# A change to a kernel

A Trainium2 kernel in Tile. Each change is traced through the code before it is run; then its result is given, and at the end why.

## The inputs

The reference program's inputs, by name, type and shape:

~~~text
x: float32 [4, 512, 512]
ctx_2048: float32 [4, 512, 512]
g_xattn: float32 [2]
g_ffn: float32 [2]
L0_xattn_w: float32 [512]
L0_xattn_u: float32 [512]
L0_ffn_w1: float32 [2048, 512]
L0_ffn_w2: float32 [2048, 512]
L0_ffn_w3: float32 [512, 2048]
L1_xattn_wq: float32 [512, 512]
L1_xattn_bq: float32 [512]
L1_xattn_wkv: float32 [1024, 512]
L1_xattn_bkv: float32 [1024]
L1_xattn_wp: float32 [512, 512]
L1_xattn_bp: float32 [512]
L1_ffn_gamma: float32 [512]
L1_ffn_W: float32 [512, 512]
~~~

## The kernel

This version passes the check below. Parts that the changes do not touch are left out, as marked.

~~~python
import math
from itertools import groupby
from contextlib import ExitStack
import concourse.bass as bass
import concourse.tile as tile
from concourse import mybir
from concourse.masks import make_identity
from concourse._compat import with_exitstack
F32 = mybir.dt.float32
F32R = mybir.dt.float32r
BF16 = mybir.dt.bfloat16
I8 = mybir.dt.int8
I32 = mybir.dt.int32
AF = mybir.ActivationFunctionType
ALU = mybir.AluOpType
AX = mybir.AxisListType
PSUM = bass.MemoryType.PSUM
DRAM = bass.MemoryType.DRAM
P = 128
MAGIC = 12582912.0
LN_EPS = 1e-5
RMS_EPS = 1e-6
NEG_INF = -1e38
# ... lines 24 to 45 left out
):
    nc = tc.nc
    NB, T, D = x.shape
    FF = w1.shape[0]
    NT, NC, NF = T // P, D // P, FF // D
    NH, DH = 16, 32
    NP = NH // 2
    QSCALE = 1.0 / math.sqrt(DH)
    GS = 64
    ROWS = 3
    NG = D // GS
    cp = ctx.enter_context(tc.tile_pool(name="const", bufs=1))
    st = ctx.enter_context(tc.tile_pool(name="state", bufs=4))
    sm = ctx.enter_context(tc.tile_pool(name="small", bufs=4))
    ring = ctx.enter_context(tc.tile_pool(name="ring", bufs=5))
    ff = ctx.enter_context(tc.tile_pool(name="ffn", bufs=2))
    wk = ctx.enter_context(tc.tile_pool(name="wkv", bufs=1))
    psum = {}
    dr = ctx.enter_context(tc.tile_pool(name="scratch", bufs=1, space=DRAM))
    ident = cp.tile([P, P], F32, name="ident")
    make_identity(nc, ident)
    identb = cp.tile([P, P], BF16, name="identb")
    nc.vector.tensor_copy(identb, ident)
    ones = cp.tile([P, P], F32, name="ones")
    nc.gpsimd.memset(ones, 1.0)
    comb = cp.tile([P, 2, DH], F32, name="comb")
# ... lines 72 to 78 left out
    magic = cp.tile([P, 2], F32, name="magic")
    nc.gpsimd.memset(magic[:, 0:1], MAGIC)
    nc.gpsimd.memset(magic[:, 1:2], -MAGIC)
    wqT = cp.tile([P, NC, D], BF16, name="wqT")
    wpT = cp.tile([P, NC, D], BF16, name="wpT")
    wfT = cp.tile([P, NC, D], BF16, name="wfT")
    gates = cp.tile([P, 4], F32, name="gates")
    wc = cp.tile([P, NC], F32, name="wc")
    uc = cp.tile([P, NC], F32, name="uc")
    wcn = cp.tile([P, NC], F32, name="wcn")
    ucn = cp.tile([P, NC], F32, name="ucn")
    bqc = cp.tile([P, NC], F32, name="bqc")
    bp_b = cp.tile([P, D], F32, name="bp_b")
    gamma_b = cp.tile([P, D], F32, name="gamma_b")
    sq = cp.tile([P, NC], F32, name="sq")
    swp_b = cp.tile([P, D], F32, name="swp_b")
    coef = cp.tile([P, 4], F32, name="coef")
    wD = [[dr.tile([P, NC, D], F32, name=f"wD{m}_{f}") for f in range(NF)] for m in range(3)]
    cD = [dr.tile([P, NC, T], F32, name=f"cD{b}") for b in range(NB)]
    kD = [[dr.tile([2, P, T], F32, name=f"kD{b}_{g}") for g in range(NC)] for b in range(NB)]
    vD = [dr.tile([P, NT, D], F32, name=f"vD{b}") for b in range(NB)]
    qD = [[dr.tile([2, P, T], F32, name=f"qD{b}_{g}") for g in range(NC)] for b in range(NB)]
    def psum_tile(name, tag, dtype=F32):
        pool, bufs = psum["now"]
        return pool.tile([P, D], dtype, name=name, tag=tag, bufs=bufs[tag])
    def bank(name, dtype=F32):
        return psum_tile(name, "m", dtype)
    def behind(ins, other):
        tc.add_manual_dep(
            ins.ins,
            other.ins.name,
            mybir.DependencyInfo(
                mybir.DependencyClass.NoSync, mybir.DependencyReason.DATA
            ),
        )
    turn = {"on": True}
    def in_turn(ins):
        if "on" in turn:
            if "ahead" in turn:
                behind(ins, turn["ahead"])
            turn["last"] = ins
        return ins
    def next_turn():
        if "last" in turn:
            turn["ahead"] = turn["last"]
    def matmul(*args, **kwargs):
        return in_turn(nc.tensor.matmul(*args, **kwargs))
    def transpose(*args):
        return in_turn(nc.tensor.transpose(*args))
    def blocks(a):
        return a.rearrange("p (c q) -> p c q", q=P)
    def bcast(row):
        return row.unsqueeze(0).to_broadcast([P, row.shape[0]])
    def columns(row):
        return row.rearrange("(c p) -> p c", p=P)
    def rsqrt(v, n):
        half = sm.tile([P, n], I32, name="rs_half", tag="rs_half")
        nc.vector.tensor_scalar(half, v.bitcast(I32), 1, None, ALU.logical_shift_right)
        y = sm.tile([P, n], F32, name="rs_y", tag="rs_y")
# ... lines 138 to 140 left out
        for _ in range(3):
            t = sm.tile([P, n], F32, name="rs_t", tag="rs_t")
            nc.vector.scalar_tensor_tensor(t, y, -0.5, v, ALU.mult, ALU.mult)
            nc.vector.tensor_tensor(t, t, y, ALU.mult)
            y2 = sm.tile([P, n], F32, name="rs_y", tag="rs_y")
# ... lines 146 to 148 left out
    def rsqrt_aside(v, n):
        half = sm.tile([P, n], I32, name="rs_half", tag="rs_half")
        nc.vector.tensor_scalar(half, v.bitcast(I32), 1, None, ALU.logical_shift_right)
        y = sm.tile([P, n], F32, name="rs_y", tag="rs_y")
# ... lines 153 to 155 left out
        for _ in range(3):
            t = sm.tile([P, n], F32, name="rs_t", tag="rs_t")
# ... lines 158 to 160 left out
            y2 = sm.tile([P, n], F32, name="rs_y", tag="rs_y")
# ... lines 162 to 164 left out
    def layernorm(xb, rms=False, tiles=range(NT), pinned=False):
        n = len(tiles)
        mv = sm.tile([P, n, 2], F32, name="mv", tag="mv")
        for i, t in enumerate(tiles):
            s6 = sm.tile([P, 6], F32, name="s6", tag="s6")
# ... lines 170 to 173 left out
        v = sm.tile([P, n], F32, name="ln_v", tag="ln_v")
# ... lines 175 to 180 left out
        r = sm.tile([P, 2, n], F32, name="ln_r", tag="ln_r", bufs=6)
# ... lines 182 to 184 left out
    def centred(dst, xb, r, t):
        nc.scalar.activation(dst, xb[:, t, :], AF.Identity, bias=r[t][1], scale=r[t][0])
    def centred_aside(dst, xb, r, t):
        nc.gpsimd.tensor_scalar(dst, xb[:, t, :], r[t][0], r[t][1], ALU.mult, ALU.add)
    def absmax(dst, src):
        nc.vector.tensor_reduce(dst, src, AX.X, ALU.max, apply_absolute_value=True)
    def quantise(dst, src, rscale, lo, hi=127.0):
        nc.vector.tensor_scalar(src, src, rscale, hi, ALU.mult, ALU.min)
        nc.vector.tensor_scalar(src, src, lo, MAGIC, ALU.max, ALU.add)
        nc.vector.tensor_scalar(dst, src, MAGIC, None, ALU.subtract)
    def int8_scale(s, r, amax):
        nc.vector.tensor_scalar(s, amax, 1.0 / 127.0, 1e-8, ALU.mult, ALU.max)
        nc.vector.reciprocal(r, s)
    def rounded(src, r):
        nc.scalar.activation(src, src, AF.Identity, bias=magic[:, 0:1], scale=r)
    def transposed_rows(dst, src):
        pt = bank("qr_ps")
        for c in range(NC):
            transpose(pt[:, c * P : (c + 1) * P], src[:, c * P : (c + 1) * P], ident)
        nc.scalar.activation(dst, blocks(pt), AF.Identity, bias=magic[:, 1:2])
    def in_steps(chains, delay):
        ahead = []
        for j, chain in enumerate(chains):
            lag = delay * j if isinstance(delay, int) else delay[j]
            ahead += [(k + lag, -j, chain) for k in range(10)]
        for _, group in groupby(sorted(ahead, key=lambda a: a[:2]), key=lambda a: a[0]):
            went = False
            for _, _, chain in group:
                went = next(chain, None) is not None or went
                next_turn()
            if went:
                yield
    def split(half, src, bias):
        nc.scalar.activation(half[:, 0, :], src, AF.Identity, bias=bias)
        nc.vector.scalar_tensor_tensor(
            half[:, 1, :], src, bias, half[:, 0, :].bitcast(F32), ALU.add, ALU.subtract
        )
    def vectors():
        for i, g in enumerate((g_xattn, g_ffn)):
            nc.sync.dma_start(out=gates[:, 2 * i : 2 * i + 2], in_=bcast(g))
        nc.scalar.activation(gates, gates, AF.Tanh)
        with nc.allow_non_contiguous_dma(reason="a few short vectors, once"):
            nc.sync.dma_start(out=wc, in_=columns(wkv_w))
            nc.sync.dma_start(out=uc, in_=columns(wkv_u))
            nc.sync.dma_start(out=bqc, in_=columns(bq))
        nc.vector.tensor_scalar(bqc, bqc, QSCALE, None, ALU.mult)
        nc.vector.tensor_scalar(wcn, wc, -1.0, None, ALU.mult)
        nc.vector.tensor_scalar(ucn, uc, -1.0, None, ALU.mult)
    class Weights:
        def __init__(self, pool):
            self.pool = pool
            self.raw, self.sign, self.wT, self.ints = {}, {}, {}, {}
            self.asum = cp.tile([P, 3, NF, NC], F32, name="asum")
            self.sp = cp.tile([P, NC], F32, name="sp")
        def load(self, key, src):
            wn = self.pool.tile([P, NC, D], F32, name="wn", tag="wn", bufs=2)
            nc.sync.dma_start(out=wn, in_=src.rearrange("(j p) c -> p j c", p=P))
            self.raw[key] = wn
# ... lines 243 to 255 left out
        def fetch(self, m, f):
            cut = slice(f * D, (f + 1) * D)
            self.load((m, f), (w1[cut, :], w2[cut, :], w3[:, cut])[m])
        def magnitudes(self, m, f, after=None):
            wn = self.raw.pop((m, f))
            for j in range(NC):
                ins = nc.scalar.activation(
                    wn[:, j, :],
                    wn[:, j, :],
                    AF.Abs,
                    accum_out=self.asum[:, m, f, j : j + 1],
                )
                if after is not None:
                    behind(ins, after)
        def signs(self, m, f, sums=True):
            sg = self.pool.tile([P, NC, D], BF16, name="sg", tag="sg", bufs=2)
            ins = nc.scalar.activation(sg, self.raw[m, f], AF.Sign)
            if f == 0 and m < 2:
                behind(ins, exps[NC - 1])
            self.sign[m, f] = sg
            if sums:
                self.magnitudes(m, f, ins)
            else:
                del self.raw[m, f]
        def turned(self, m, f):
            wT = ring.tile([P, NC, D], F32R, name="wT", tag="w")
            yield from self.transposed(
                self.sign.pop((m, f)), lambda c: wT[:, c, :], m + f if f else None
            )
            nc.sync.dma_start(out=wD[m][f], in_=wT.bitcast(F32))
            self.wT[m, f] = wT
        def mean_abs(self, sums, count):
            tot = bank("tot_ps")[:, 0:1]
            matmul(tot, lhsT=ones, rhs=sums, start=True, stop=True)
            m = sm.tile([P, 1], F32, name="mean", tag="mean")
            nc.vector.tensor_scalar(m, tot, 1.0 / count, None, ALU.mult)
            return m
        def mean(self, m):
            s = sm.tile([P, 1], F32, name="asum1", tag="asum1")
            nc.vector.tensor_reduce(
                s, self.asum[:, m].rearrange("p f j -> p (f j)"), AX.X, ALU.add
            )
            return self.mean_abs(s, FF * D)
        def up_scales(self):
            nc.vector.tensor_scalar(coef[:, 0:1], self.mean(0), 0.5, None, ALU.mult)
            nc.vector.tensor_tensor(coef[:, 1:2], coef[:, 0:1], self.mean(1), ALU.mult)
        def down_scale(self):
            nc.vector.tensor_tensor(coef[:, 2:3], self.mean(2), gates[:, 2:3], ALU.mult)
        def rounded(self, key):
            wn = self.raw.pop(key)
            am = sm.tile([P, NC], F32, name="w_am", tag="w_am")
            absmax(am, wn)
            s = sq if key == "q" else self.sp
            r = sm.tile([P, NC], F32, name="w_r", tag="w_r")
            int8_scale(s, r, am)
            wi = self.pool.tile([P, NC, D], BF16, name="wi", tag="sg", bufs=2)
            for j in range(NC):
                quantise(wi[:, j, :], wn[:, j, :], r[:, j : j + 1], -127.0)
            self.ints[key] = wi
            if key == "q":
                nc.vector.tensor_scalar(sq, sq, QSCALE, None, ALU.mult)
        def ternary_sums(self):
            wn = self.raw["f"]
            part = sm.tile([P, GS], F32, name="w_part", tag="w_part", bufs=1)
            self.fsum = fsum = cp.tile([P, 1], F32, name="fsum")
            pieces = wn.rearrange("p j c -> p (j c)").rearrange("p (a c) -> p a c", a=GS)
            nc.vector.tensor_reduce(part, pieces, AX.X, ALU.add, apply_absolute_value=True)
            nc.vector.tensor_reduce(fsum, part, AX.X, ALU.add)
        def ternary(self):
            wn = self.raw.pop("f")
            mf = self.mean_abs(self.fsum, D * D)
            nc.vector.tensor_scalar(mf, mf, 1e-5, None, ALU.add)
            nc.vector.tensor_scalar(
                coef[:, 3:4], mf, gates[:, 3:4], 1.0 / 127.0, ALU.mult, ALU.mult
            )
            rf = cp.tile([P, 1], F32, name="rf")
            nc.vector.reciprocal(rf, mf)
            wi = self.pool.tile([P, NC, D], BF16, name="wi", tag="sg", bufs=2)
            for j in range(NC):
                quantise(wi[:, j, :], wn[:, j, :], rf, -1.0, 1.0)
            self.ints["f"] = wi
        def ints_turned(self, key):
            dst = {"q": wqT, "p": wpT, "f": wfT}[key]
            yield from self.transposed(self.ints.pop(key), lambda c: dst[:, c, :], 0)
        def output_scales(self):
            pb = bank("pb_ps")
            for j in range(NC):
                full = self.pool.tile([P, P], F32, name="w_full", tag="w_full", bufs=2)
                nc.vector.tensor_copy(full, self.sp[:, j : j + 1].to_broadcast([P, P]))
                transpose(pb[:, j * P : (j + 1) * P], full, ident)
            nc.vector.tensor_scalar(swp_b, pb, gates[:, 1:2], None, ALU.mult)
            nc.sync.dma_start(out=bp_b, in_=bcast(bp))
            nc.vector.tensor_scalar(bp_b, bp_b, gates[:, 1:2], None, ALU.mult)
    class Context:
        def __init__(self, pool):
            self.pool = pool
            self.bkc = pool.tile([P, NC], F32, name="bkc")
            self.bv_b = gamma_b
            self.wkvT = pool.tile([P, NC, 2 * D], F32, name="wkvT")
            self.cT, self.cn, self.raw = {}, {}, []
            self.second = st.tile([P, NC, T], F32, name="cT1", tag="xb")
        def transposed(self, dst, src):
            pt = bank("ct_ps")
            for c in range(NC):
                transpose(pt[:, c * P : (c + 1) * P], src[:, c * P : (c + 1) * P], ident)
            nc.scalar.copy(dst, blocks(pt))
        def fetch(self, b):
            if b < 2:
                cn = [
                    ff.tile([P, 2, D], F32, name="cn", tag=("xp", "hr")[b], bufs=3 - b)
                    for _ in range(2)
                ]
            else:
                whole = self.pool.tile([P, NC, D], F32, name="cn", tag="wn", bufs=2)
                cn = [whole[:, 2 * h : 2 * h + 2, :] for h in range(2)]
            rows = cond[b].rearrange("(j p) c -> p j c", p=P)
            for h in range(2):
                nc.sync.dma_start(out=cn[h], in_=rows[:, 2 * h : 2 * h + 2, :])
            self.cn[b] = cn
        def load(self, b):
            if b == 1:
                cT = self.second
            else:
                cT = self.pool.tile([P, NC, T], F32, name=f"cT{b}", tag="cT")
            self.cT[b] = cT
            for t in range(NT):
                self.transposed(cT[:, :, t * P : (t + 1) * P], self.cn[b][t // 2][:, t % 2, :])
            del self.cn[b]
            if b > 1:
                nc.sync.dma_start(out=cD[b], in_=cT)
        def weights(self, i):
            wn = ring.tile([P, NC, D], F32, name="wkv_n", tag="w")
            half = wkv[i * D : (i + 1) * D, :]
            nc.sync.dma_start(out=wn, in_=half.rearrange("(j p) c -> p j c", p=P))
            self.raw.append(wn)
            if i:
                return
            with nc.allow_non_contiguous_dma(reason="a short vector, once"):
                nc.sync.dma_start(out=self.bkc, in_=columns(bkv[0:D]))
            nc.sync.dma_start(out=self.bv_b, in_=bcast(bkv[D : 2 * D]))
        def weights_turned(self, i):
            wn = self.raw[i]
            for j in range(NC):
                at = i * D + j * P
                self.transposed(self.wkvT[:, :, at : at + P], wn[:, j, :])
        def keys_values(self, b, tag):
            cT = self.cT[b]
            store = lambda: None
            for g in range(NC):
                kp = psum_tile("k_ps", tag)
# ... lines 406 to 413 left out
                half = self.pool.tile([P, 2, T], F32R, name="k_half", tag="k_half", bufs=2)
# ... lines 415 to 420 left out
            for t in range(NT):
# ... lines 422 to 430 left out
                V = self.pool.tile([P, D], F32, name="V", tag="k_half", bufs=2)
# ... lines 432 to 436 left out
    def load_batch(b):
        xb = st.tile([P, NT, D], F32, name=f"xb{b}", tag="xb")
        rows = x[b].rearrange("(t p) d -> p t d", p=P)
        if b:
            nc.sync.dma_start(out=xb, in_=rows)
        else:
            for t in range(NT):
                nc.sync.dma_start(out=xb[:, t, :], in_=rows[:, t, :])
        return xb
    exps = {}
    def wkv_layer(b, xb):
        kT = wk.tile([P, NC, T], F32, name=f"wk_k{b}", tag="wk_k")
# ... lines 449 to 453 left out
        for t in range(NT):
            if b or t == 0:
                xn = wk.tile([P, D], F32, name="wk_xn", tag="wk_v")
            else:
                xn = ff.tile([P, D], F32, name="wk_xn", tag="ff_a", bufs=3)
# ... lines 459 to 464 left out
        def chunk(c):
            def row(name):
                if b == 0 and c % 3:
                    return ff.tile([P, T + 1], F32, name=name, tag=(None, "ff_a", "xp")[c % 3], bufs=3)
                return wk.tile([P, T + 1], F32, name=name, tag=name)
            if b > 1:
                v = wk.tile([P, T], F32, name="wk_v", tag="wk_v")
# ... lines 472 to 479 left out
            if b == 0 and c < 3:
                e = ring.tile([P, 4, T], F32, name="wk_e", tag="w")
            else:
                e = wk.tile([P, 4, T], F32, name="wk_e", tag="wk_e")
# ... lines 484 to 536 left out
    def grouped(a):
        return a.rearrange("p (g c) -> p g c", c=GS)
    def quantised(src):
        s = sm.tile([P, NG], F32, name="qg_s", tag="qg_s")
        absmax(s, grouped(src))
        nc.vector.tensor_scalar(s, s, 1e-5, 1.0 / 127.0, ALU.max, ALU.mult)
        r = sm.tile([P, NG], F32, name="qg_r", tag="qg_r")
        nc.vector.reciprocal(r, s)
        qi = ff.tile([P, D], I8, name="qg_i", tag="qg_i", bufs=1)
# ... lines 546 to 548 left out
        qb = ff.tile([P, D], BF16, name="qg_b", tag="qg_b", bufs=1)
# ... lines 550 to 554 left out
    def parts(src, tag, bufs, pool=None):
        pt = bank("tp_ps")
        for c in range(NC):
            transpose(pt[:, c * P : (c + 1) * P], src[:, c * P : (c + 1) * P], ident)
        part = (pool or ff).tile([P, 2, D], F32R, name=tag, tag=tag, bufs=bufs)
        nc.scalar.copy(part[:, 0, :], pt)
        nc.vector.tensor_tensor(
            part[:, 1, :], pt, part[:, 0, :].bitcast(F32), ALU.subtract
        )
        return part
    def ffn_layer(xb, made=None):
# ... lines 566 to 568 left out
        def inputs(t):
            xn = ff.tile([P, D], F32, name="ff_xn", tag="ff_a", bufs=3)
            centred(xn, xb, r, t)
            hidden[t] = quantised(xn)
        def inputs_parts(t):
            last = t == 3 and made
            xparts[t] = parts(hidden.pop(t), "xp", 1 if last else 3, made.pool if last else None)
        def weights(m, f):
            if made:
                wT[m, f] = made.wT.pop((m, f))
            else:
                wT[m, f] = ring.tile([P, NC, D], F32R, name="wT", tag="w")
                nc.sync.dma_start(out=wT[m, f].bitcast(F32), in_=wD[m][f])
# ... lines 582 to 596 left out
        def gate(hp):
            z = ff.tile([P, D], F32, name="ff_z", tag="ff_a", bufs=3)
            nc.scalar.activation(z, hp, AF.Tanh, scale=coef[:, 0:1])
            nc.vector.scalar_tensor_tensor(z, z, 1.0, hp, ALU.add, ALU.mult)
            return z
        def gated(t, f, z, hp):
            nc.vector.scalar_tensor_tensor(z, hp, coef[:, 1:2], z, ALU.mult, ALU.mult)
            hidden[t, f] = quantised(z)
        def gate_parts(t, f):
            hparts[t, f] = parts(hidden.pop((t, f)), "hr", 2)
        def down(t, f):
# ... lines 608 to 612 left out
            for c in range(NC):
                for n in range(2):
                    matmul(
                        acc[t],
                        lhsT=part[:, n, c * P : (c + 1) * P],
                        rhs=wT[2, f][:, c, :],
                        start=(f == 0 and c == 0 and n == 0),
                        stop=(f == NF - 1 and c == NC - 1 and n == 1),
                    )
            if f == NF - 1:
# ... lines 623 to 625 left out
                )
        units = [
            (size * k + i, f) for k in range(NT // size) for f in range(NF) for i in range(size)
        ]
        for t in range(size):
# ... lines 631 to 633 left out
            yield
        for t in range(0 if size < NT else NT, size):
            inputs_parts(t)
            yield
        if not made:
            weights(0, 0)
            weights(1, 0)
        for n in range(len(units) + 2):
            now = n < len(units)
            if now:
                t, f = units[n]
                i = t % size
                if i == min(1, size - 1) and not made:
                    weights(2, f)
                after = units[n + 1] if n + 1 < len(units) else None
                if after and after[1] != f and not made:
                    weights(0, after[1])
                z = gate(up(t, f, 0))
            yield
            if n > 1:
                down(*units[n - 2])
            yield
            if size == NT and n + 1 < NT:
                inputs_parts(n + 1)
                next_turn()
            if now:
                gated(t, f, z, up(t, f, 1))
            if now and after and after[1] != f and not made:
                weights(1, after[1])
            yield
            if 0 < n <= len(units):
                gate_parts(*units[n - 1])
            if now and size < NT:
                next_turn()
                if (t, f) in ((0, 1), (1, 2)):
                    inputs(f + 1)
                elif (t, f) in ((1, 1), (1, 3)):
                    inputs_parts(2 if f == 1 else 3)
            if n < len(units) + 1:
                yield
    whole = {}
    def attention_layer(b, xb, pool, tiles=range(NT)):
        lo, n = tiles[0] * P, len(tiles) * P
        alone = b == NB - 1
        if b not in whole:
            whole[b] = (
                pool.tile([P, NC, T], BF16, name="at_xqT", tag="at_xqT", bufs=1),
                pool.tile([P, T], F32, name="at_sxb", tag="at_sxb", bufs=1),
                pool.tile([P, NT, D], F32, name="at_o", tag="at_o", bufs=1),
            )
        xqT, sxb, o_all = whole[b]
        def row(name, dtype=F32):
            return pool.tile([P, D], dtype, name=name, tag="at_row", bufs=ROWS)
        def prepared(t, r):
            xn = row("at_xn")
            centred_aside(xn, xb, r, t)
            s = sm.tile([P, 2], F32, name="at_s", tag="at_s")
            yield True
            absmax(s[:, 0:1], xn)
            int8_scale(s[:, 0:1], s[:, 1:2], s[:, 0:1])
            rounded(xn, s[:, 1:2])
            full = row("at_full")[:, 0:P]
            nc.gpsimd.tensor_scalar(full, ones, s[:, 0:1], None, ALU.mult)
            yield True
            transposed_rows(xqT[:, :, t * P : (t + 1) * P], xn)
            sp = bank("sx_ps")[:, 0:P]
            transpose(sp, full, ident)
            nc.scalar.copy(sxb[:, t * P : (t + 1) * P], sp)
            nc.gpsimd.tensor_tensor(xb[:, t, :], xb[:, t, :], bp_b, ALU.add)
            yield True
        for t in tiles[::2]:
            r = layernorm(xb, tiles=range(t, t + 2))
            yield from in_steps([prepared(t, r), prepared(t + 1, r)], 1)
        qR, kR, V, PT, sums, made, lanes, out_s = {}, {}, {}, {}, {}, {}, {}, {}
        def rows(a):
            return slice(DH * a, DH * (a + 1))
        def project(g):
            qp = bank("q_ps")[:, 0:n]
            for c in range(NC):
                matmul(
                    qp,
                    lhsT=wqT[:, c, g * P : (g + 1) * P],
                    rhs=xqT[:, c, lo : lo + n],
                    start=(c == 0),
                    stop=(c == NC - 1),
                )
            q = row("at_q")[:, 0:n]
            nc.vector.scalar_tensor_tensor(
                q, qp, sq[:, g : g + 1], sxb[:, lo : lo + n], ALU.mult, ALU.mult
            )
            half = [row("at_half", F32R)[:, 0:n] for _ in range(2)]
            bias = bqc[:, g : g + 1]
            nc.scalar.activation(half[0], q, AF.Identity, bias=bias)
            nc.vector.scalar_tensor_tensor(
                half[1], q, bias, half[0].bitcast(F32), ALU.add, ALU.subtract
            )
            for i in range(2):
                nc.sync.dma_start(out=qD[b][g][i, :, lo : lo + n], in_=half[i].bitcast(F32))
        def stack(dst, src, order):
            for a, i in enumerate(order):
                nc.sync.dma_start(
                    out=dst[rows(a), :, :].bitcast(F32),
                    in_=src[i].rearrange("(j p) t -> p j t", p=DH),
                )
        def pair(p):
            return slice(64 * (p % 2), 64 * (p % 2) + 64)
        def fetch_keys(p):
            resident[:] = resident[-1:] + [p]
            kR[p] = pool.tile([P, 2, T], F32R, name="at_kR", tag="at_kR")
            stack(kR[p], kD[b][p // 2][:, pair(p), :], (0, 1, 0, 1))
        def fetch_queries(k):
            p, h = units[k]
            qR[k] = pool.tile([P, 2, 2 * P], F32R, name="at_qR", tag="at_qR", bufs=3)
            at = lo + 2 * P * h
            stack(qR[k], qD[b][p // 2][:, pair(p), at : at + 2 * P], (0, 0, 1, 1))
        def fetch_values(g):
            V[g] = pool.tile([P, NT, P], F32, name="at_V", tag="at_V")
            nc.sync.dma_start(out=V[g], in_=vD[b][:, :, g * P : (g + 1) * P])
        units = [(p, h) for p in range(NP) for h in range(len(tiles) // 2)]
        if alone:
            units[-8:] = [(p, h) for h in range(2) for p in ((4, 5, 6, 7), (7, 4, 5, 6))[h]]
        resident = []
        def next_keys(k):
            for j in range(k + 1, len(units)):
                p = units[j][0]
                if p not in resident:
                    if resident[0] not in [u[0] for u in units[k + 1 : j]]:
                        fetch_keys(p)
                    return
        def scores(k, i, t):
            p, h = units[k]
            if k not in sums:
                sums[k] = sm.tile([P, 2, 2], F32, name="at_sum", tag="at_sum")
            at = t * P
            sp = psum_tile("s_ps", "hp")
            matmul(
                sp, lhsT=qR[k][:, i, at : at + P], rhs=kR[p][:, i, :], start=True, stop=True
            )
            nm = sm.tile([P, 1], F32, name="at_nm", tag="at_nm", bufs=8)
            nc.vector.tensor_reduce(nm, sp, AX.X, ALU.max, negate=True)
            lanes[k, i, t] = pool.tile([P, T], F32, name="at_P", tag="at_P", bufs=6)
            nc.scalar.activation(
                lanes[k, i, t],
                sp,
                AF.Exp,
                bias=nm,
                accum_out=sums[k][:, t, i : i + 1],
            )
        def turned(k, i, t):
            if k not in PT:
                PT[k] = pool.tile([P, 2, NT, 2 * P], F32, name="at_PT", tag="at_PT", bufs=1)
            w = lanes.pop((k, i, t))
            pt = psum_tile("pt_ps", "acc" if alone else "m")
            for m in range(NT):
                transpose(pt[:, m * P : (m + 1) * P], w[:, m * P : (m + 1) * P], ident)
            dst = PT[k][:, i, :, t * P : (t + 1) * P]
            if alone and i:
                made[k] = nc.vector.tensor_copy(dst, blocks(pt))
            else:
                made[k] = nc.scalar.copy(dst, blocks(pt))
        def values(k):
            p, h = units[k]
            acc = bank("o_ps")[:, 0 : 2 * P]
            for m in range(2):
                for i in range(2):
                    for a in range(2):
                        mm = matmul(
                            acc[rows(2 * i + a), :],
                            lhsT=V[p // 2][:, 2 * a + m, rows(2 * (p % 2) + i)],
                            rhs=PT[k][:, i, 2 * a + m, :],
                            start=(m == 0),
# ... lines 805 to 808 left out
            out_s[k] = pool.tile([P, 2 * P], F32, name="at_os", tag="at_os", bufs=1)
            nc.scalar.copy(out_s[k], acc)
        def collect(k):
            p, h = units[k]
            os = out_s.pop(k)
            pt = bank("ot_ps")[:, 0:P]
            for t in range(2):
                matmul(
                    pt[:, t * 64 : (t + 1) * 64],
                    lhsT=os[:, t * P : (t + 1) * P],
                    rhs=comb.rearrange("p i d -> p (i d)"),
                    start=True,
                    stop=True,
                )
            rt = sm.tile([P, 2, 2], F32, name="at_rt", tag="at_rt")
            nc.vector.reciprocal(rt, sums.pop(k))
            at = tiles[0] + 2 * h
            nc.vector.tensor_tensor(
                o_all[:, at : at + 2, p * 64 : p * 64 + 64].rearrange(
                    "p t (i d) -> p t i d", d=DH
                ),
                pt.rearrange("p (t i d) -> p t i d", i=2, d=DH),
                rt.unsqueeze(3).to_broadcast([P, 2, 2, DH]),
                ALU.mult,
            )
        project(0)
        fetch_keys(0)
        fetch_values(0)
        fetch_queries(0)
        yield
        project(1)
        fetch_queries(1)
        yield
        def project_out(t):
            s = sm.tile([P, 2], F32, name="at_s", tag="at_s")
            o = o_all[:, t, :]
            absmax(s[:, 0:1], o)
            int8_scale(s[:, 0:1], s[:, 1:2], s[:, 0:1])
            rounded(o, s[:, 1:2])
            yield True
            oqT = pool.tile([P, NC, P], BF16, name="at_oqT", tag="at_oqT")
            transposed_rows(oqT, o)
            yield True
            pp = bank("p_ps")
            for c in range(NC):
                matmul(
                    pp, lhsT=oqT[:, c, :], rhs=wpT[:, c, :], start=(c == 0), stop=(c == NC - 1)
                )
            y = row("at_y")
            nc.vector.scalar_tensor_tensor(y, pp, s[:, 0:1], swp_b, ALU.mult, ALU.mult)
            (nc.vector if alone else nc.gpsimd).tensor_tensor(
                xb[:, t, :], xb[:, t, :], y, ALU.add
            )
            yield True
        def together(chains):
            for _ in chains[0]:
                for chain in chains[1:]:
                    next(chain, None)
                next_turn()
                yield True
        def end(ts):
            yield from together([project_out(t) for t in ts])
            means, scale = statistics(xb, ts)
            yield from together([ternary(b, xb, pool, t, means, scale) for t in ts])
        ahead, behind_it = end((0, 1)), end((2, 3))
        def aside(k, i):
            for _ in range({(-3, 1): 1, (-2, 1): 1, (-1, 0): 2}.get((k - len(units), i), 0)):
                if alone:
                    next_turn()
                    next(ahead)
        for k in range(len(units) + 2):
            now, before = k < len(units), 0 < k <= len(units)
            for i in range(2):
                if now:
                    scores(k, i, 0)
            yield
            if k > 1:
                values(k - 2)
            next_turn()
            for i in range(2):
                if before:
                    turned(k - 1, i, 0)
            aside(k, 0)
            yield
            for i in range(2):
                if now:
                    scores(k, i, 1)
            yield
            for i in range(2):
                if before:
                    turned(k - 1, i, 1)
            next_turn()
            if k > 1:
                collect(k - 2)
            if now:
                p, h = units[k]
                next_keys(k)
                if h == 0 and p % 2 == 0 and p // 2 + 2 < NC:
                    next_turn()
                    project(p // 2 + 2)
                if p % 2 and h == (0 if alone else 1) and p // 2 + 1 < NC:
                    fetch_values(p // 2 + 1)
                if k + 2 < len(units):
                    fetch_queries(k + 2)
            aside(k, 1)
            yield
        if alone:
            for one in (ahead, behind_it, ahead):
                next_turn()
                next(one)
                yield
            yield from behind_it
        else:
            yield from in_steps([project_out(t) for t in tiles], 1)
    def statistics(xb, tiles):
        n = len(tiles)
        mv = sm.tile([P, n, 2], F32, name="mv", tag="mv")
        for i, t in enumerate(tiles):
            s6 = sm.tile([P, 6], F32, name="s6", tag="s6")
            nc.vector.bn_stats(s6, xb[:, t, :])
            nc.vector.bn_aggr(mv[:, i, :], s6)
        v = sm.tile([P, n], F32, name="ln_v", tag="ln_v")
        nc.vector.tensor_scalar(v, mv[:, :, 1], LN_EPS, RMS_EPS, ALU.add, ALU.mult)
        nc.vector.tensor_tensor(v, v, mv[:, :, 1], ALU.add)
        y = rsqrt_aside(v, n)
        m = sm.tile([P, n], F32, name="ln_m", tag="ln_m")
        nc.vector.tensor_scalar(m, mv[:, :, 0], -1.0, None, ALU.mult)
        at = {t: slice(i, i + 1) for i, t in enumerate(tiles)}
        return {t: m[:, at[t]] for t in tiles}, {t: y[:, at[t]] for t in tiles}
    def ternary(b, xb, pool, t, r, scale=None):
        last = b == NB - 1
        xn = pool.tile([P, D], F32, name="tf_xn", tag="at_row", bufs=ROWS)
        s = sm.tile([P, 3], F32, name="tf_s", tag="tf_s")
        if last:
            nc.vector.scalar_tensor_tensor(
                xn, xb[:, t, :], r[t], gamma_b, ALU.add, ALU.mult
            )
            absmax(s[:, 0:1], xn)
            nc.vector.tensor_scalar(s[:, 0:1], s[:, 0:1], scale[t], 1e-5, ALU.mult, ALU.add)
        else:
            centred_aside(xn, xb, r, t)
            nc.gpsimd.tensor_tensor(xn, xn, gamma_b, ALU.mult)
            yield True
            absmax(s[:, 0:1], xn)
            nc.vector.tensor_scalar(s[:, 0:1], s[:, 0:1], 1e-5, None, ALU.add)
        nc.vector.reciprocal(s[:, 1:2], s[:, 0:1])
        if last:
            nc.vector.tensor_scalar(
                s[:, 1:2], s[:, 1:2], scale[t], 127.0, ALU.mult, ALU.mult
            )
        else:
            nc.vector.tensor_scalar(s[:, 1:2], s[:, 1:2], 127.0, None, ALU.mult)
        nc.vector.tensor_tensor(s[:, 2:3], s[:, 0:1], coef[:, 3:4], ALU.mult)
        rounded(xn, s[:, 1:2])
        yield True
        xT = pool.tile([P, NC, P], BF16, name="tf_xT", tag="at_oqT")
        transposed_rows(xT, xn)
        yield True
        fp = bank("f_ps")
        for c in range(NC):
            matmul(fp, lhsT=xT[:, c, :], rhs=wfT[:, c, :], start=(c == 0), stop=(c == NC - 1))
        xt = xb[:, t, :]
        nc.vector.scalar_tensor_tensor(xt, fp, s[:, 2:3], xt, ALU.mult, ALU.add)
        nc.sync.dma_start(out=out[b, t * P : (t + 1) * P, :], in_=xt)
        yield True
    def ternary_layer(b, xb, pool):
        r = layernorm(xb, rms=True)
        yield from in_steps([ternary(b, xb, pool, t, r) for t in range(NT)], 1)
    def next_batch(b):
        xs[b] = load_batch(b)
        yield
        yield from wkv_layer(b, xs[b])
    def late(make):
        yield from make()
    def place(line):
        k = line["step"]
        for start, end, steps in line["parts"]:
            if k < steps:
                at = start + (end - start) * k / steps
                return (math.floor(at * SLOTS) + 0.8) / SLOTS if line["aside"] else at
            k -= steps
        return end
    def run(until):
        while lines:
            now = min(lines, key=place)
            if place(now) > until:
                return
            try:
                next(now["gen"])
                now["step"] += 1
                next_turn()
            except StopIteration:
                lines.remove(now)
    lines = []
    SLOTS = NT * NF + 1
    def line(gen, *parts, aside=False):
        lines.append({"gen": gen, "parts": parts, "step": 0, "aside": aside})
    xs = {}
    with (
        tc.tile_pool(name="boot", bufs=1) as boot,
        tc.tile_pool(name="boot_ps", bufs=1, space=PSUM) as boot_ps,
    ):
# ... lines 1011 to 1013 left out
        def event(place, *calls):
            def once():
                for call in calls:
                    call()
                yield
            line(once(), (place, place, 1))
        def at_us(us):
            return 0.3 * us / 88.0
        def at_unit(n):
            return 0.3 + 0.67 * n / 16.0
        xs[0] = load_batch(0)
        vectors()
        context.weights(0)
        context.fetch(0)
        context.weights(1)
        context.fetch(1)
        line(
            wkv_layer(0, xs[0]),
            (at_us(3.0), at_us(9.0), 4),
            (at_us(11.0), at_us(15.0), 4),
# ... lines 1034 to 1058 left out
        ):
            event(at_us(fetch), lambda m=m, f=f: made.fetch(m, f))
            do = made.magnitudes if f else made.signs
            event(at_us(use), lambda m=m, f=f, do=do: do(m, f))
        for m, us in ((0, 49.0), (1, 58.0)):
            line(made.turned(m, 0), (at_us(us), at_us(us + 8.0), 4))
        event(at_unit(-0.05), made.up_scales)
        for m, f, load, sign, end in (
            (2, 0, -0.4, 0.5, 1.6),
            (0, 1, 0.5, 1.5, 2.6),
# ... lines 1069 to 1076 left out
        ):
            event(at_unit(load), lambda m=m, f=f: made.fetch(m, f))
            event(at_unit(sign), lambda m=m, f=f: made.signs(m, f, m == 2))
            line(made.turned(m, f), (at_unit(end - 0.8), at_unit(end + 0.1), 4))
        event(at_unit(12.0), made.down_scale)
        for b, load, over, start in ((2, 0.7, 2.0, 3.6), (3, 9.0, 9.75, 9.8)):
            event(at_unit(load), lambda b=b: context.fetch(b))
            event(at_unit(over), lambda b=b: context.load(b))
            line(
                late(lambda b=b: context.keys_values(b, "m")),
                (at_unit(start + 0.2), at_unit(start + 6.0), 8),
            )
        for key, w, load in (("q", wq, 11.0), ("p", wp, 12.1), ("f", wf, 13.3)):
            event(at_unit(load), lambda key=key, w=w: made.load(key, w))
            if key == "f":
                event(at_unit(load + 0.8), made.ternary_sums)
                event(at_unit(load + 1.2), made.ternary)
            else:
                event(at_unit(load + 1.0), lambda key=key: made.rounded(key))
            line(made.ints_turned(key), (at_unit(load + 1.6), at_unit(load + 2.4), 4))
        event(at_unit(14.7), made.output_scales)
        line(
            late(lambda: ffn_layer(xs[0], made)),
            (at_us(67.0), at_us(70.0), 3),
            (at_us(76.0), at_us(76.0), 1),
            (at_unit(0), at_unit(16), 64),
            (at_unit(16), at_unit(16.4), 7),
        )
        line(next_batch(1), (at_unit(0.5), at_unit(0.5), 1), (at_unit(0.6), at_unit(0.6), 1), (at_unit(2.0), at_unit(5.0), 4), (at_unit(5.0), at_unit(14.0), 32))
        for b in (2, 3):
            line(
                next_batch(b),
                (b - 1.0 - 4.2 / SLOTS, b - 1.0 - 4.2 / SLOTS, 1),
                (b - 1.0 - 3.2 / SLOTS, b - 1.0 - 3.2 / SLOTS, 1),
                (b - 1.0 + 1.8 / SLOTS, b - 1.0 + 5.8 / SLOTS, 4),
                (b - 1.0 + 5.05 / SLOTS, b - 1.0 + 13.05 / SLOTS, 32),
            )
        run(0.99)
    nc.sync.dma_start(out=gamma_b, in_=bcast(gamma))
    ps = ctx.enter_context(tc.tile_pool(name="ps", bufs=1, space=PSUM))
    psum["now"] = ps, {"m": 3, "hp": 3, "acc": 2}
    at = ctx.enter_context(tc.tile_pool(name="att", bufs=2))
    for b in range(NB):
        if b:
            early = (0.99, 1.0, 4) if b == 1 else (b - 0.19, b - 0.1, 3), (b - 0.08, b, 1)
            line(
                late(lambda b=b: ffn_layer(xs[b])),
                *((early[0],) if b == 1 else early),
                (b, b + 16 / SLOTS, 64),
                (b + 16 / SLOTS, b + 17.75 / SLOTS, 7),
            )
        start = b + 1 + 4.95 / SLOTS
        end = start + 18 / SLOTS
        line(
            late(lambda b=b: attention_layer(b, xs[b], at)),
            (b + 1.0 if b == 0 else b + 0.7, b + 1.03 if b == 0 else b + 0.9, 4),
            (b + 1 + 1.7 / SLOTS, b + 1 + 3.7 / SLOTS, 4),
            (b + 1 + 3.75 / SLOTS, b + 1 + 4.35 / SLOTS, 2),
            (start, end, 72),
            (end, end + 2.4 / SLOTS, 6),
            (end + 2.4 / SLOTS, end + 3.4 / SLOTS, 4),
        )
        if b < NB - 1:
            line(
                late(lambda b=b: ternary_layer(b, xs[b], at)),
                (end + (3 if b < NB - 2 else 4.5) / SLOTS, end + (8 if b < NB - 2 else 12) / SLOTS, 7),
                aside=True,
            )
    run(NB + 9)
_INS = [
    "x",
    "ctx_2048",
    "g_xattn",
    "g_ffn",
# ... lines 1151 to 1164 left out
def kernel(**inputs):
    import numpy as _np
    import concourse.bacc as _bacc
    from concourse.bass_utils import run_bass_kernel_spmd as _run
    nc = _bacc.Bacc("TRN2", target_bir_lowering=False, num_devices=1)
    arrays, args = {}, []
    for name in _INS:
        a = _np.ascontiguousarray(inputs[name])
        arrays[f"in_{name}_dram"] = a
        args.append(
            nc.dram_tensor(
# ... lines 1176 to 1179 left out
    args.append(nc.dram_tensor("out_0_dram", shape, F32, kind="ExternalOutput").ap())
# ... lines 1181 to 1185 left out
~~~

## The check

Each version is built for the chip and then run in the instruction-level simulator with its race detector on. The run must end, and the outputs must be finite and agree with the reference within bounds. A version can fail by a data race, a semaphore race, a deadlock, NaN or inf, wrong values, a read of memory that it has not written, or a refusal by the build. The simulator fills memory that was never written with NaN and refuses most reads of bytes that still belong to an earlier tile. Tile gives a tile its slot at its first write; tiles of one tag take their slots in the order in which the code first writes them, while other ready work may be reordered; a deadlock over slots is found when the kernel is built.

## Change 1, to the kernel above

~~~diff
--- before.py
+++ after.py
@@ -340,9 +340,11 @@
         def output_scales(self):
             pb = bank("pb_ps")
             for j in range(NC):
-                full = self.pool.tile([P, P], F32, name="w_full", tag="w_full", bufs=2)
-                nc.vector.tensor_copy(full, self.sp[:, j : j + 1].to_broadcast([P, P]))
-                transpose(pb[:, j * P : (j + 1) * P], full, ident)
+                transpose(
+                    pb[:, j * P : (j + 1) * P],
+                    self.sp[:, j : j + 1].to_broadcast([P, P]),
+                    ident,
+                )
             nc.vector.tensor_scalar(swp_b, pb, gates[:, 1:2], None, ALU.mult)
             nc.sync.dma_start(out=bp_b, in_=bcast(bp))
             nc.vector.tensor_scalar(bp_b, bp_b, gates[:, 1:2], None, ALU.mult)
@@ -692,12 +694,10 @@
             absmax(s[:, 0:1], xn)
             int8_scale(s[:, 0:1], s[:, 1:2], s[:, 0:1])
             rounded(xn, s[:, 1:2])
-            full = row("at_full")[:, 0:P]
-            nc.gpsimd.tensor_scalar(full, ones, s[:, 0:1], None, ALU.mult)
             yield True
             transposed_rows(xqT[:, :, t * P : (t + 1) * P], xn)
             sp = bank("sx_ps")[:, 0:P]
-            transpose(sp, full, ident)
+            transpose(sp, s[:, 0:1].to_broadcast([P, P]), ident)
             nc.scalar.copy(sxb[:, t * P : (t + 1) * P], sp)
             nc.gpsimd.tensor_tensor(xb[:, t, :], xb[:, t, :], bp_b, ALU.add)
             yield True
@@ -738,7 +738,6 @@
         def pair(p):
             return slice(64 * (p % 2), 64 * (p % 2) + 64)
         def fetch_keys(p):
-            resident[:] = resident[-1:] + [p]
             kR[p] = pool.tile([P, 2, T], F32R, name="at_kR", tag="at_kR")
             stack(kR[p], kD[b][p // 2][:, pair(p), :], (0, 1, 0, 1))
         def fetch_queries(k):
@@ -749,17 +748,9 @@
         def fetch_values(g):
             V[g] = pool.tile([P, NT, P], F32, name="at_V", tag="at_V")
             nc.sync.dma_start(out=V[g], in_=vD[b][:, :, g * P : (g + 1) * P])
-        units = [(p, h) for p in range(NP) for h in range(len(tiles) // 2)]
-        if alone:
-            units[-8:] = [(p, h) for h in range(2) for p in ((4, 5, 6, 7), (7, 4, 5, 6))[h]]
-        resident = []
-        def next_keys(k):
-            for j in range(k + 1, len(units)):
-                p = units[j][0]
-                if p not in resident:
-                    if resident[0] not in [u[0] for u in units[k + 1 : j]]:
-                        fetch_keys(p)
-                    return
+        halves = len(tiles) // 2
+        ahead = 3 - halves
+        units = [(p, h) for p in range(NP) for h in range(halves)]
         def scores(k, i, t):
             p, h = units[k]
             if k not in sums:
@@ -832,13 +823,23 @@
                 ALU.mult,
             )
         project(0)
-        fetch_keys(0)
-        fetch_values(0)
-        fetch_queries(0)
+        if not alone:
+            fetch_keys(0)
+            fetch_values(0)
+            fetch_queries(0)
         yield
         project(1)
-        fetch_queries(1)
+        if not alone:
+            fetch_queries(1)
         yield
+        if alone:
+            fetch_keys(0)
+            fetch_queries(0)
+            yield
+            fetch_keys(1)
+            fetch_values(0)
+            fetch_queries(1)
+            yield
         def project_out(t):
             s = sm.tile([P, 2], F32, name="at_s", tag="at_s")
             o = o_all[:, t, :]
@@ -866,16 +867,11 @@
                     next(chain, None)
                 next_turn()
                 yield True
-        def end(ts):
+        def end():
+            ts = tiles
             yield from together([project_out(t) for t in ts])
             means, scale = statistics(xb, ts)
             yield from together([ternary(b, xb, pool, t, means, scale) for t in ts])
-        ahead, behind_it = end((0, 1)), end((2, 3))
-        def aside(k, i):
-            for _ in range({(-3, 1): 1, (-2, 1): 1, (-1, 0): 2}.get((k - len(units), i), 0)):
-                if alone:
-                    next_turn()
-                    next(ahead)
         for k in range(len(units) + 2):
             now, before = k < len(units), 0 < k <= len(units)
             for i in range(2):
@@ -888,7 +884,6 @@
             for i in range(2):
                 if before:
                     turned(k - 1, i, 0)
-            aside(k, 0)
             yield
             for i in range(2):
                 if now:
@@ -902,22 +897,19 @@
                 collect(k - 2)
             if now:
                 p, h = units[k]
-                next_keys(k)
-                if h == 0 and p % 2 == 0 and p // 2 + 2 < NC:
-                    next_turn()
-                    project(p // 2 + 2)
-                if p % 2 and h == (0 if alone else 1) and p // 2 + 1 < NC:
+                if h == 0:
+                    if p + ahead < NP:
+                        fetch_keys(p + ahead)
+                    if p % 2 == 0 and p // 2 + 2 < NC:
+                        next_turn()
+                        project(p // 2 + 2)
+                if h == halves - 1 and p % 2 and p // 2 + 1 < NC:
                     fetch_values(p // 2 + 1)
                 if k + 2 < len(units):
                     fetch_queries(k + 2)
-            aside(k, 1)
             yield
         if alone:
-            for one in (ahead, behind_it, ahead):
-                next_turn()
-                next(one)
-                yield
-            yield from behind_it
+            yield from end()
         else:
             yield from in_steps([project_out(t) for t in tiles], 1)
     def statistics(xb, tiles):
@@ -1127,20 +1119,45 @@
             )
         start = b + 1 + 4.95 / SLOTS
         end = start + 18 / SLOTS
-        line(
-            late(lambda b=b: attention_layer(b, xs[b], at)),
-            (b + 1.0 if b == 0 else b + 0.7, b + 1.03 if b == 0 else b + 0.9, 4),
-            (b + 1 + 1.7 / SLOTS, b + 1 + 3.7 / SLOTS, 4),
-            (b + 1 + 3.75 / SLOTS, b + 1 + 4.35 / SLOTS, 2),
-            (start, end, 72),
-            (end, end + 2.4 / SLOTS, 6),
-            (end + 2.4 / SLOTS, end + 3.4 / SLOTS, 4),
-        )
         if b < NB - 1:
             line(
+                late(lambda b=b: attention_layer(b, xs[b], at)),
+                (b + 1.0 if b == 0 else b + 0.7, b + 1.03 if b == 0 else b + 0.9, 4),
+                (b + 1 + 1.7 / SLOTS, b + 1 + 3.7 / SLOTS, 4),
+                (b + 1 + 3.75 / SLOTS, b + 1 + 4.35 / SLOTS, 2),
+                (start, end, 72),
+                (end, end + (2.4 if b < NB - 2 else 3.6) / SLOTS, 6),
+            )
+            line(
                 late(lambda b=b: ternary_layer(b, xs[b], at)),
-                (end + (3 if b < NB - 2 else 4.5) / SLOTS, end + (8 if b < NB - 2 else 12) / SLOTS, 7),
+                *(
+                    ((end + 3 / SLOTS, end + 8 / SLOTS, 7),)
+                    if b < NB - 2
+                    else ((end + 4 / SLOTS, end + 11 / SLOTS, 7),)
+                ),
                 aside=True,
+            )
+            continue
+        def on(n):
+            return b + 1 + (3.951 + n) / SLOTS
+        for h in range(2):
+            n = 8 * h + 0.001 * h
+            rows, queries = (
+                ((b + 0.7, b + 0.9, 4), (b + 15.8 / SLOTS, b + 17.8 / SLOTS, 2)),
+                ((on(0.8), on(4.8), 4), (on(4.9), on(5.7), 2)),
+            )[h]
+            line(
+                late(lambda b=b, h=h: attention_layer(b, xs[b], at, range(2 * h, 2 * h + 2))),
+                rows,
+                queries,
+                (on(n - 2.15 + h * 0.95), on(n - 0.19), 1),
+                (on(n - 0.19), on(n - 0.19), 1),
+                (on(n), on(n + 10), 40),
+                *(
+                    ((on(n + 9.8), on(n + 12.8), 6),)
+                    if h
+                    else ((on(9.8), on(9.8), 1), (on(12.0), on(15.0), 3), (on(15.9), on(17.9), 2))
+                ),
             )
     run(NB + 9)
 _INS = [
~~~

### Trace

1. Hunks in order.
- `output_scales`: the `w_full` tile and its copy go; the transpose reads `self.sp[:, j : j + 1].to_broadcast([P, P])`.
- `prepared`: `at_full` (tag `at_row`) and its GpSimd write go; the transpose into `sx_ps` reads `s[:, 0:1].to_broadcast([P, P])`.
- `fetch_keys`: the `resident` bookkeeping goes; tag `at_kR`, pool `att`, 2 slots.
- `units`: plain order over `halves`; `ahead = 3 - halves`.
- Prologue: when `alone`, fetches move to two extra steps, with keys 0 and 1.
- `end()` covers `tiles`; `aside` goes.
- Loop tail: `fetch_keys(p + ahead)` at `h == 0`; values fetched at `h == halves - 1`.
- Schedule: batch 3 becomes two lines A (tiles 0-1) and B (tiles 2-3); batch 2's tail times shift.

2. Sizes. NH·DH = 512 = D and the `cond` layout give NC = NT = 4; FF = 2048 gives NF = 4, so SLOTS = 17; NB = 4. Positions below are in slots, with `on(n)` = (b+1) + 3.951 + n.

3. Broadcast operand on TensorE. The data operand is fp32 in SBUF: dim 0 steps one row, and the free dim has step 0 and count 128. The values equal those of `full` (ones × s). `int8_scale` writes `s[:, 0:1]` before the read, and Tile tracks it. The Trainium skill does not say whether a zero step is accepted on a TensorE operand, so a refusal by the build stays possible. The `at_s` tile was already held until `project_out`-style reads. Correction: in `prepared` its last read was the GpSimd write and is now the transpose one step later; 4 slots serve 2 chains.

4. Keys for b < 3. `halves` = 2, `ahead` = 1. k=0 fetches keys 1, and k=2 (p=1) fetches keys 2 after both p=0 units have been scored, so slot reuse waits only on earlier instructions. k=12 (p=6) fetches keys 7; k=14 fetches none. Values: k=3 fetches V[1]. k=7 fetches V[2] into V[0]'s slot, whose last reader `values(3)` ran at k=5. That is closed.

5. Keys for b = 3. `halves` = 1, `ahead` = 2, 8 units. The prologue fetches kR[0] and kR[1]. At k=0 both `scores(0, i, t)` rounds are traced before `fetch_keys(2)`, which takes kR[0]'s slot. At the end of k, kR[k+1] and kR[k+2] are live: 2 slots. At the end of k=5, kR[7] is fetched. One line alone fits exactly. Queries: `project(2)` at k=0 and `project(3)` at k=2 precede `fetch_queries(4)` at k=2 and `fetch_queries(6)` at k=4.

6. Values for one line. V[1] at k=1. V[2] at k=3: V[0]'s last reader is `values(1)`, traced in step 1 of k=3, before the fetch in step 3. V[3] at k=5 follows `values(3)`. It fits, with at most 2 live.

7. Step counts. A yields: `prepared` pair in `in_steps` with lag 1 gives 4 steps; 2 for projections; 2 for fetches; 40 in the loop. `place` uses the step count before `next`, so step index s runs the code up to yield s+1. Step 6 (`fetch_keys(0)`) is at on(n − 2.15 + 0.95h), step 7 at on(n − 0.19), and loop step j at on(n + j/4).

8. B's fetches against A. B's step 6 is at on(6.801): `fetch_keys(0)`. A's last key fetch was kR[7] at on(5.75). `scores(6, i, 1)` runs at on(6.5), so A's kR[6] has no later reader and B's kR[0] takes that slot. B's step 7 at on(7.811) follows A's `scores(7, i, 1)` at on(7.5), so B's kR[1] takes kR[7]'s slot. B's V[0]: A's V[2] (units 4, 5) is last read by `values(5)` at k=7, on(7.25), which is earlier. B's V[1] at on(9.751) needs A's V[3], last read by `values(7)` at on(9.25). qR has 3 slots: A's qR[7] is fetched at on(5.75). At on(6.801) only qR[7] is live, so there is room.

9. Single-slot tags `at_PT` and `at_os`. A: `values(6)` on(8.25) precedes `turned(7, i, 0)`; `values(7)` is at on(9.25). B's first `turned(0, i, 0)` is at on(9.251), after it; the 0.001 offset closes this. `at_os`: A's out_s[7] is written at on(9.25) and collected at on(9.75); B's first is at on(10.251). `at_P` has 6 slots. At on(8.001), A's 4 lanes of unit 7 plus B's 2 make 6. A frees 2 at on(8.25) and B takes 2 at on(8.501), the same pattern as within one line. `at_sum`: A's 6 and 7 plus B's 0 and 1 make 4 of 4 at on(9.001). Correction: sums[6] is collected at on(8.75), so 3 are live.

10. A's start against batch 2. Batch 2's start is 3 + 4.95 and its loop takes 18 slots, ending at 4 + 5.95. A's first key fetch, on(−2.15), is at 4 + 1.80. Batch 2's iteration k begins at slot 4.95 + k − 17 relative to 4. k=12 ends at 0.70 with keys 7. k=13 (p=6, h=1) scores at 0.95 and 1.45, so kR[6] is done before 1.80. A's kR[1] is at 4 + 3.761; batch 2's k=15 begins at 2.95 and scores last at 3.45, which is earlier. V: batch 2's V[2] (units 8-11) is last read at k=13; A's V[0] fits. A's V[1] at on(1.75) = 5.70 follows `values(15)` at k=17, 5.20. PT: batch 2's `values(15)` at 5.20 precedes A's `turned(0)` at on(1.25) = 5.201.

11. `whole` tags with `bufs=1`. A's `xqT` and `sxb` are first written near 3.8 (slot 13.6 of period 3). Batch 2's last `project(3)` is at k=4, slot 9.7, which is earlier. A's `at_o` is first written by `collect(0)` at on(2.75) = 6.70. Batch 2's `project_out` steps now run over 5.95 + 0.6j, j = 0…5. Tile t's chain reads `o_all` in its second step, group t+1: tile 3 at j=4, slot 8.35; tile 1 at j=2, slot 7.15; tile 0 at j=1, slot 6.55. So A's `collect(0)` at 6.70 writes the new `at_o` while batch 2's `absmax(o)` for tiles 2 and 3 (7.15, 7.75) are traced later. In the passing version batch 3's first collect was at start + 2.75 = 7.70, against batch 2's steps 5.95 + 0.4j with the last read at j=4, 7.55. That order is now reversed.

12. Does this become a cycle? The `collect` matmuls do not need the slot; the VectorE write does, while holding `ot_ps` (tag `m`, 3 slots). Tile may run later-traced ready VectorE work first. The release needs `transposed_rows(oqT, o)` for tile 3 at 8.35, whose transposes are chained by `in_turn` behind all earlier-traced TensorE turns and need an `m` bank in tag order. Blocked `ot_ps` banks: `collect(0)` at 6.70 and `collect(1)` at 7.70; `collect(2)` at 8.70 is later. Two banks are held, so one stays free to cycle through `o_ps`, `q_ps`, `qr_ps` and `p_ps`, each evacuated without `at_o`. `at_sum`: sums 0 and 1 are released by the reciprocal, not by the write. `at_rt` holds 2 of 4. `at_row` has 3 slots, with `at_q` and two halves at 6.70 released by DMA. The chain can finish through one bank, so the wait resolves without a cycle.

13. `end()`. A's tiles 0-1 run from on(9.8); `project_out` reads columns written by collect(7) at on(9.75). `at_oqT` has 2 slots and `together` uses 2. A's ternary `xT` at on(15.9) is consumed at on(16.9), and B's oqT comes after on(17.8). `xn` rows are held from on(14) to on(15.9): 2 of 3, and B's last `project(3)` at on(10.75) is earlier. The deciding lines of `values` and `layernorm` are partly left out.

14. Forecast. The slot timings are tuned and close. The inverted `at_o` order should resolve through the third `m` bank, though with no margin. The riskiest new access is the zero-step transpose operand: `int8_scale` and Tile's tracking order it, but its legality is unsettled. A pass is expected, with a refusal by the build next and a deadlock after that.

Verdict before the run: it passes the check (chance of passing: 57 in 100).

### Result

The version deadlocked.

~~~text
DeadlockException: Deadlock detected!
Tile at_o_9384 (needed by I-10695, InstTensorTensor from kernel.py::817) is waiting for a slot of tag 'at_o' (without tag= or offset=, a tile's tag is its name) of pool 'att' (bufs=1); all of that tag's slots are held by at_o_6830.
Tile at_half_10709 (needed by I-10711, InstTensorScalarPtr from kernel.py::727) is waiting for a slot of tag 'at_row' of pool 'att' (bufs=3); all of that tag's slots are held by at_half_10708, at_q_10706, at_xn_10605.
Tile at_s_10832 (needed by I-10833, InstTensorReduce from kernel.py::190) is waiting for a slot of tag 'at_s' (without tag= or offset=, a tile's tag is its name) of pool 'small' (bufs=4); all of that tag's slots are held by at_s_10607, at_s_10612, at_s_10666, at_s_10746.
Tile qr_ps_10838 (needed by I-10839, InstMatmult from kernel.py::127) is waiting for a slot of tag 'm' of pool 'ps' (bufs=3); all of that tag's slots are held by ot_ps_10690, ot_ps_10814, p_ps_10758.
Tile at_kR_10944 (needed by I-10945, InstDMACopy from kernel.py::734) is waiting for a slot of tag 'at_kR' (without tag= or offset=, a tile's tag is its name) of pool 'att' (bufs=2); all of that tag's slots are held by at_kR_10696, at_kR_10820.
Tile at_V_11060 (needed by I-11061, InstDMACopy from kernel.py::750) is waiting for a slot of tag 'at_V' (without tag= or offset=, a tile's tag is its name) of pool 'att' (bufs=2); all of that tag's slots are held by at_V_10598, at_V_10825.
Tile at_qR_11062 (needed by I-11063, InstDMACopy from kernel.py::734) is waiting for a slot of tag 'at_qR' (without tag= or offset=, a tile's tag is its name) of pool 'att' (bufs=3); all of that tag's slots are held by at_qR_10714, at_qR_10827, at_qR_10949.
If the tiles on a line above must be live at the same time, raise bufs= for their tag or give some of them another tag.
  line 1198, in kernel: with tile.TileContext(nc) as tc:
~~~

## Trying a fix

`at_o_9384` waits because `collect(0)` of batch 3 is traced at slot 6.70, before batch 2's last `at_o` reads (8.35), as step 11 found. Step 12's one free bank is missing: `ot_ps_10690`, `ot_ps_10814` and `p_ps_10758` fill tag `m`. The last needs an `at_y` row behind `at_half_10709`; B's `at_xn_10605` keeps that row and needs its own transposes in `m`. So `project(3)`, needing all three `at_row` slots, falls inside B's rows at `on(0.8)` onward. A repair must trace batch 2's reads before 6.70 and B's rows after `project(3)`, or free a slot of the cycle in another way; times suffice, without space. The same slip is printed again: batch 2's `ternary` rows (9.8 to 14.8) straddle B's projections at 12.70 and 14.70.

~~~diff
--- before.py
+++ after.py
@@ -1127,5 +1127,5 @@
                 (b + 1 + 3.75 / SLOTS, b + 1 + 4.35 / SLOTS, 2),
                 (start, end, 72),
-                (end, end + (2.4 if b < NB - 2 else 3.6) / SLOTS, 6),
+                (end, end + (2.4 if b < NB - 2 else 1.0) / SLOTS, 6),
             )
             line(
@@ -1134,5 +1134,5 @@
                     ((end + 3 / SLOTS, end + 8 / SLOTS, 7),)
                     if b < NB - 2
-                    else ((end + 4 / SLOTS, end + 11 / SLOTS, 7),)
+                    else ((end + 4 / SLOTS, end + 6.8 / SLOTS, 7),)
                 ),
                 aside=True,
@@ -1145,5 +1145,5 @@
             rows, queries = (
                 ((b + 0.7, b + 0.9, 4), (b + 15.8 / SLOTS, b + 17.8 / SLOTS, 2)),
-                ((on(0.8), on(4.8), 4), (on(4.9), on(5.7), 2)),
+                ((on(2.8), on(4.8), 4), (on(4.9), on(5.7), 2)),
             )[h]
             line(
~~~

Batch 2's last `at_o` read moves to 6.62, before 6.70. B's rows run from 6.75 to 8.25, after `project(3)` and before its own projections at 8.85. Batch 2's `ternary` rows are free by 11.8, before 12.70. At most three `at_row` and four `at_s` tiles are then live in trace order, and no tile grows. Left-out lines and the simulator's view of the zero-step transpose operand remain the risks, the latter being untested so far. Chance of passing: 80 in 100.

The patched version passed the check.

The run confirms that the three hunks together cure the fault; none ran alone, nor was the patched version run on a chip. "A repair must trace" B's rows after `project(3)` is too strong: the passing kernel's `prepared` itself reaches four `at_row` tiles in trace order for three slots. "At most three `at_row`" is also false over the whole patched run: batch 1's first `ternary` row (slot 8.8 of period 3, freed at 10.8) is still live when batch 2's `project(3)` at 9.70 writes its three, which makes four; that wait resolves, so the count shows where to look and does not by itself prove a deadlock. The patch gives up the later spread of batch 2's `project_out` and `ternary`; a second `at_o` slot is another place, untried, if 8 KiB per partition fit.

## Why change 1 failed

The rule, from Tile's slot order: a tile waits until a slot's holder is released, and tiles of one tag are first written in code order. A wait on a reader that stands later in the code is harmless only if that reader can run ahead with the slots that remain. In the original kernel batch 3's first `collect` (7.70) followed batch 2's last `at_o` read (7.55), so that wait looked backward.

On a chip. The build stops while the instructions are being ordered, so no program exists and nothing reaches a chip.

The trace in hindsight. Step 11 found the inverted `at_o` order, and its times recount correctly. Step 12 dismissed it: "one stays free to cycle through `o_ps`, `q_ps`, `qr_ps` and `p_ps`, each evacuated without `at_o`" and "`at_row` has 3 slots, with `at_q` and two halves at 6.70 released by DMA."

It assumed nothing else held a row. No step placed line B's `prepared` steps, `(on(0.8), on(4.8), 4)`: 4.751, 5.751, 6.751, 7.751. In trace order the two `xn` tiles and the three of `project(3)` make five rows for `ROWS = 3`. `at_q` is released by the write of `half[1]`, not by DMA, and `p_ps` is evacuated into `row("at_y")`.

Step 3's "4 slots serve 2 chains" is also false, since `project_out` uses `at_s` too. The zero-step transpose operand, ranked riskiest in step 14, stands in the patched version.

To carry over. When a schedule change makes a write wait for a slot whose holder is read later in the code, follow the evacuation of every remaining PSUM bank to the SBUF tag it writes. Count that tag's live tiles across all interleaved lines, prologue steps included, before calling the bank free.
